# A change to a kernel

A Trainium2 kernel in Tile for eight cores. Each change is traced through the code before it is run; then its result is given, and at the end why.

## The inputs

From the reference program:

~~~python
kernel_name = 'mk_vit_tower_d1_tok_img1024_r4_b50127'
~~~

The reference program's inputs, by name, type and shape, before any split over the cores:

~~~text
x: bfloat16 [64, 3, 96, 96]
L0_tok_W: bfloat16 [256, 768]
L0_tok_b: bfloat16 [256]
L0_tok_class_token: bfloat16 [1, 1, 256]
L0_tok_pos_embedding: bfloat16 [1, 37, 256]
L0_attn_Wq: bfloat16 [256, 256]
L0_attn_bq: bfloat16 [256]
L0_attn_Wk: bfloat16 [256, 256]
L0_attn_bk: bfloat16 [256]
L0_attn_Wv: bfloat16 [256, 256]
L0_attn_bv: bfloat16 [256]
L0_attn_Wo: bfloat16 [256, 256]
L0_attn_bo: bfloat16 [256]
L0_attn_R: bfloat16 [16, 16]
L0_ffn_rms_w: bfloat16 [256]
L0_ffn_gate_w: bfloat16 [8, 256]
L0_ffn_W1: bfloat16 [8, 256, 1024]
L0_ffn_b1: bfloat16 [8, 1024]
L0_ffn_W2: bfloat16 [8, 1024, 256]
L0_ffn_b2: bfloat16 [8, 256]
~~~

## The kernel

This version passes the check below.

~~~python
import numpy as np
import ml_dtypes
import concourse.bass as bass
from concourse import mybir
from concourse.libnrt import ArmIdentity, get_dma_mask_from_physical
F32 = mybir.dt.float32
FR = mybir.dt.float32r
BF = mybir.dt.bfloat16
F16 = mybir.dt.float16
I32 = mybir.dt.int32
ALU = mybir.AluOpType
ACT = mybir.ActivationFunctionType
AX = mybir.AxisListType
ENG = mybir.EngineType
PSUM = bass.MemoryType.PSUM
NB = 8
S = 38
T = NB * S
GR = [(0, 3), (3, 3), (6, 2)]
E = 8
CAP = 296
def input_shard_spec():
    return {"x": (("core_a", "core_b", "hbm"), None, None, None)}
def _consts():
    bf = ml_dtypes.bfloat16
    i = np.arange(128)
    c1 = np.eye(128, dtype=np.float32).astype(bf)
    c = np.zeros((128, 4 * 128), np.float32)
    c[:, 0:128] = (i[:, None] // 16) == (i[None, :] // 16)
    c[:, 128:256] = i[:, None] < i[None, :]
    for t in range(114):
        n = t % S
        if n < 37:
            c[n, 256 + t] = 1
            c[37, 256 + t] = n > 0
            c[38, 256 + t] = n == 0
    c[0:16, 384:512] = np.arange(16)[:, None] == (i[None, :] % 16)
    f = np.zeros((128, 168), np.float32)
    for t in range(114):
        f[t, t // S] = (t % S) < 37
        f[t, 3] = (t % S) < 37
    f[:, 4] = 1e-5
    f[:, 5] = 1e-11
    f[:, 6] = 1e-8
    f[:, 7] = i
    f[:, 8] = i + 128
    f[:, 9] = i + 256
    for g, (_, nb) in enumerate(GR):
        f[:, 10 + g] = np.where((i < nb * S) & (i % S < 37), -1e20, 1e20)
    f[:, 16:144] = np.eye(128)
    f[:, 144:168] = np.arange(24) % 8 != 0
    iota = np.broadcast_to(np.arange(CAP, dtype=np.float16), (128, CAP)).copy()
    return c1, c.astype(bf), f, iota
def kernel(tc, ins, outs):
    nc = tc.nc
    out = outs[0]
    c1_d, c2_d, cf_d, io_d = _consts()
    c1_d = nc.inline_tensor(c1_d, name="c1_c")
    c2_d = nc.inline_tensor(c2_d, name="c2_c")
    cf_d = nc.inline_tensor(cf_d, name="cf_c")
    io_d = nc.inline_tensor(io_d, name="io_c")
    V, A, P, G = nc.vector, nc.scalar, nc.tensor, nc.gpsimd
    SP = nc.sync
    from contextlib import ExitStack
    st = ExitStack()
    with st:
        sb = st.enter_context(tc.tile_pool(name="sb", bufs=1))
        wk = st.enter_context(tc.tile_pool(name="wk", bufs=3))
        x = ins["x"]
        xsb = [sb.tile([72, 16 * 96], BF, name=f"x{g}", tag="x3", bufs=6) for g in range(2)]
        wt_sb = sb.tile([128, 2, 768], BF, name="wt_sb", tag="x3", bufs=6)
        wa = {n: sb.tile([128, 2, 256], BF, name=f"w{n}_sb") for n in "qkvo"}
        idt = sb.tile([128, 128], BF, name="idt")
        c2 = sb.tile([128, 512], BF, name="c2")
        cf = sb.tile([128, 168], F32, name="cf")
        iota = sb.tile([128, CAP], F16, name="iota")
        p39 = sb.tile([39, 256], BF, name="p39")
        b6 = sb.tile([6, 128], BF, name="b6")
        rms8 = sb.tile([8, 256], BF, name="rms8")
        r16 = sb.tile([16, 16], BF, name="r16")
        rows = sb.tile([1, 2, 256], BF, name="rows")
        gw = sb.tile([8, 256], BF, name="gw")
        b2 = sb.tile([8, 256], BF, name="b2")
        b1 = sb.tile([128, 1024], BF, name="b1")
        w1 = [sb.tile([128, 2, 1024], BF, name=f"w1_{e}") for e in range(E)]
        w2 = [sb.tile([128, 8, 256], BF, name=f"w2_{e}") for e in range(E)]
        def ldx(g):
            SP.dma_start(out=xsb[g][:], in_=x[4 * g:4 * g + 4].rearrange("b c (gh ph) w -> (b c gh) (ph w)", ph=16))
        def ldw(eng, n):
            eng.dma_start(out=wa[n][:], in_=ins[f"L0_attn_W{n}"][:, :].rearrange("(t p) k -> p t k", p=128))
        A.dma_start(out=idt[:], in_=c1_d[:, :])
        ldx(0)
        ldx(1)
        A.dma_start(out=wt_sb[:], in_=ins["L0_tok_W"][:, :].rearrange("(t p) k -> p t k", p=128))
        A.preload_act_table_set("natural_log_exp_and_others")
        SP.dma_start(out=c2[:], in_=c2_d[:, :])
        ldw(SP, "k")
        SP.dma_start(out=p39[0:37, :], in_=ins["L0_tok_pos_embedding"][0])
        ldw(SP, "q")
        SP.dma_start(out=cf[:], in_=cf_d[:, :])
        ldw(SP, "v")
        ldw(SP, "o")
        wz = sb.tile([128, 256], BF, name="wz")
        V.memset(wz[:], 0.0)
        G.dma_start(out=p39[37:38, :], in_=ins["L0_tok_b"][:].unsqueeze(0))
        G.dma_start(out=p39[38:39, :], in_=ins["L0_tok_class_token"][0])
        G.dma_start(out=b6[0:2, :], in_=ins["L0_attn_bq"][:].rearrange("(t p) -> t p", p=128))
        G.dma_start(out=b6[2:4, :], in_=ins["L0_attn_bk"][:].rearrange("(t p) -> t p", p=128))
        G.dma_start(out=r16[:], in_=ins["L0_attn_R"][:, :])
        G.dma_start(out=b6[4:6, :], in_=ins["L0_ffn_rms_w"][:].rearrange("(t p) -> t p", p=128))
        pt = sb.tile([128, 2, 3, T], BF, name="pt")
        ptz = pt[:].rearrange("p h c (b s) -> p (h c b) s", s=S)
        V.memset(ptz[:, :, 0:1], 0.0)
        V.memset(ptz[:, :, 37:38], 0.0)
        ones = sb.tile([128, 128], BF, name="ones")
        V.memset(ones[:], 1.0)
        onesf = sb.tile([128, 8], F32, name="onesf")
        V.memset(onesf[:], 1.0)
        G.dma_start(out=rows[:, 0, :], in_=ins["L0_attn_bv"][:].unsqueeze(0))
        G.dma_start(out=rows[:, 1, :], in_=ins["L0_attn_bo"][:].unsqueeze(0))
        G.dma_start(out=gw[:], in_=ins["L0_ffn_gate_w"][:, :])
        G.dma_start(out=rms8[:], in_=ins["L0_ffn_rms_w"][:].unsqueeze(0).to_broadcast([8, 256]))
        G.dma_start(out=iota[:], in_=io_d[:, :])
        G.dma_start(out=b2[:], in_=ins["L0_ffn_b2"][:, :])
        G.memset(b1[:], 0.0)
        G.dma_start(out=b1[0:8, :], in_=ins["L0_ffn_b1"][:, :])
        for e in range(E):
            SP.dma_start(out=w1[e][:], in_=ins["L0_ffn_W1"][e].rearrange("(t p) f -> p t f", p=128))
            SP.dma_start(out=w2[e][:], in_=ins["L0_ffn_W2"][e].rearrange("(t p) d -> p t d", p=128))
        idb = idt[:]
        blk = c2[:, 0:128]
        tri = c2[:, 128:256]
        e39 = c2[0:39, 256:384]
        rep = c2[0:16, 384:512]
        idf = cf[:, 16:144]
        bdn = sb.tile([128, 128], FR, name="bdn")
        bd1 = sb.tile([128, 128], FR, name="bd1")
        idr = sb.tile([128, 128], FR, name="idr")
        xh = sb.tile([128, 3, 256], BF, name="xh")
        G.tensor_scalar(bdn[:], blk, -1.0 / 32.0, None, op0=ALU.mult)
        G.tensor_copy(bd1[:], blk)
        G.memset(xh[96:128, 0:2, :], 0.0)
        G.memset(xh[64:128, 2, :], 0.0)
        G.tensor_copy(idr[:], idf)
        gc = sb.tile([8, 256], F32, name="gc")
        gm = sb.tile([8, 1], F32, name="gm")
        G.tensor_tensor(gc[:], gw[:], rms8[:], op=ALU.mult)
        V.tensor_reduce(gm[:], gc[:], axis=AX.X, op=ALU.add)
        G.tensor_scalar(gm[:], gm[:], 1.0 / 256, None, op0=ALU.mult)
        G.tensor_scalar(gc[:], gc[:], gm[:, 0:1], None, op0=ALU.subtract)
        h2 = sb.tile([128, 3, 256], F32, name="h2")
        G.memset(h2[96:128, 0:2, :], 0.0)
        G.memset(h2[64:128, 2, :], 0.0)
        psF = st.enter_context(tc.tile_pool(name="psF", bufs=1, space=PSUM))
        psA_cm = tc.tile_pool(name="psA", bufs=4, space=PSUM)
        psA = psA_cm.__enter__()
        def bank(shape, dt=F32):
            return psA.tile(shape, dt, tag="b", name="bank")
        hp0 = psF.tile([128, 256], F32, tag="f0", name="hp0")
        hp1 = psF.tile([128, 256], F32, tag="f1", name="hp1")
        hp2 = psF.tile([128, 256], F32, tag="f3", name="hp2")
        fill = psF.tile([128, 256], F32, tag="f2", name="fill")
        hps = [hp0[:], hp1[:], hp2[:]]
        def warm(n):
            for _ in range(n):
                P.matmul(fill[:], wz[:, 0:128], wz[:], start=True, stop=True)
        warm(12)
        wtT = sb.tile([128, 6, 256], BF, name="wtT", tag="x3", bufs=6)
        def xpose(g):
            xp = sb.tile([72, 6, 16, 16], BF, name=f"xp{g}", tag="x3", bufs=6)
            xv = xsb[g][:].rearrange("p (ph gw pw) -> p gw ph pw", ph=16, gw=6)
            V.tensor_copy(xp[:, 0:4], xv[:, 0:4])
            A.copy(xp[:, 4:6], xv[:, 4:6])
            for hh in range(2):
                tp = bank([128, 6, 72], BF)
                for gwi in range(6):
                    P.transpose(tp[:, gwi, :], xp[:, gwi, hh * 8:(hh + 1) * 8, :].rearrange("p a b -> p (a b)"), idb[0:72, 0:72])
                src = tp[:].rearrange("p gw (b c gh) -> p c b gh gw", b=4, c=3)
                dst = pt[:, hh].rearrange("p c (b s) -> p c b s", s=S)[:, :, 4 * g:4 * g + 4, 1:37].rearrange(
                    "p c b (gh gw) -> p c b gh gw", gh=6)
                for c in range(3):
                    if (c + hh) % 2 == 0:
                        V.tensor_copy(dst[:, c], src[:, c])
                    else:
                        A.copy(dst[:, c], src[:, c])
        def wpose(h):
            tp = bank([128, 3, 256], BF)
            for k in range(3):
                for t in range(2):
                    P.transpose(tp[:, k, t * 128:(t + 1) * 128], wt_sb[:, t, (h * 3 + k) * 128:(h * 3 + k + 1) * 128], idb)
            if h == 0:
                V.tensor_copy(wtT[:, h * 3:h * 3 + 3, :], tp[:])
            else:
                A.copy(wtT[:, h * 3:h * 3 + 3, :], tp[:])
        xpose(0)
        xpose(1)
        wpose(0)
        wpose(1)
        wT = {}
        def apose(n, eng):
            wT[n] = sb.tile([128, 2, 256], FR, name=f"wT{n}")
            tp = bank([128, 2, 256], BF)
            for k in range(2):
                for t in range(2):
                    P.transpose(tp[:, k, t * 128:(t + 1) * 128], wa[n][:, t, k * 128:(k + 1) * 128], idb)
            if eng is A:
                A.copy(wT[n][:], tp[:])
            else:
                V.tensor_copy(wT[n][:], tp[:])
        apose("k", A)
        apose("q", V)
        apose("v", A)
        apose("o", A)
        xlT = sb.tile([128, 2, T], FR, name="xlT")
        for g, (b0, nb) in enumerate(GR):
            m, t0 = nb * S, b0 * S
            hp = hps[g]
            P.matmul(hp[0:m, :], e39[:, 0:m], p39[:], start=True, stop=False)
            for hh in range(2):
                for c in range(3):
                    P.matmul(hp[0:m, :], pt[:, hh, c, t0:t0 + m], wtT[:, c * 2 + hh, :], start=False, stop=(hh == 1 and c == 2))
        xls = []
        mvs = []
        for g, (b0, nb) in enumerate(GR):
            m = nb * S
            s6 = wk.tile([128, 6], F32, name="l16")
            mv = wk.tile([128, 2], F32, name="l1mv")
            V.bn_stats(s6[0:m, :], hps[g][0:m, :])
            V.bn_aggr(mv[0:m, :], s6[0:m, :])
            mvs.append(mv)
            rs = wk.tile([128, 1], F32, name="rs")
            A.activation(rs[0:m], mv[0:m, 1:2], ACT.Ln, bias=cf[0:m, 4:5])
            A.activation(rs[0:m], rs[0:m], ACT.Exp, scale=-0.5)
            xl = wk.tile([128, 256], F32, name="xl")
            V.tensor_scalar(xl[0:m, :], hps[g][0:m, :], mv[0:m, 0:1], rs[0:m, 0:1], op0=ALU.subtract, op1=ALU.mult)
            xls.append(xl)
            if g == 0:
                mp = bank([128, 6], BF)
                P.transpose(mp[:], b6[:], idb[0:6, 0:6])
                bqk = sb.tile([128, 6], F32, name="bqk")
                V.tensor_copy(bqk[:], mp[:])
                rp = bank([128, 128])
                P.matmul(rp[:].rearrange("p (h d) -> p h d", h=8), rep, r16[:].unsqueeze(1).to_broadcast([16, 8, 16]), start=True, stop=True)
                bdr = sb.tile([128, 128], FR, name="bdr")
                V.scalar_tensor_tensor(bdr[:], rp[:], 0.25, blk, op0=ALU.mult, op1=ALU.mult)
        for g, (b0, nb) in enumerate(GR):
            m, t0 = nb * S, b0 * S
            tp = bank([128, 2, 128])
            for k in range(2):
                P.transpose(tp[:, k, 0:m], xls[g][0:m, k * 128:(k + 1) * 128], idf[0:m, 0:m])
            if g == 1:
                V.tensor_copy(xlT[:, :, t0:t0 + m], tp[:, :, 0:m])
            else:
                A.copy(xlT[:, :, t0:t0 + m], tp[:, :, 0:m])
        qk = {}
        def proj(n, bi):
            raw = sb.tile([128, 2, T], FR, name=f"{n}T", tag="q", bufs=4)
            sq = sb.tile([128, 2, T], FR, name=f"{n}sq", tag="q", bufs=4)
            for o in range(2):
                pq = bank([128, T])
                for k in range(2):
                    P.matmul(pq[:], wT[n][:, k, o * 128:(o + 1) * 128], xlT[:, k, :], start=(k == 0), stop=(k == 1))
                A.activation(sq[:, o, :], pq[:], ACT.Square, bias=bqk[:, bi + o:bi + o + 1])
                V.tensor_scalar(raw[:, o, :], pq[:], bqk[:, bi + o:bi + o + 1], None, op0=ALU.add)
            qk[n] = (raw, sq)
        kp = sb.tile([128, 3, 256], FR, name="kp")
        vs = sb.tile([128, 3, 256], F32, name="vs")
        vx = sb.tile([128, 3, 4, 256], FR, name="vx", tag="v12")
        qp = sb.tile([128, 2, T], FR, name="qp")
        zb = sb.tile([128, 2, T], F32, name="zb")
        proj("k", 2)
        for g, (b0, nb) in enumerate(GR):
            m, t0 = nb * S, b0 * S
            vv = bank([128, 256])
            P.matmul(vv[0:m, :], ones[0:1, 0:m], rows[:, 0, :], start=True, stop=False)
            for k in range(2):
                P.matmul(vv[0:m, :], xlT[:, k, t0:t0 + m], wT["v"][:, k, :], start=False, stop=(k == 1))
            A.copy(vs[0:m, g, :], vv[0:m, :])
            for b in range(nb):
                (G if (g, b) in ((0, 2), (1, 2)) else V).tensor_scalar(vx[0:m, g, b, :], vs[0:m, g, :], cf[0:m, b:b + 1], None, op0=ALU.mult)
        proj("q", 0)
        for g, (b0, nb) in enumerate(GR):
            m, t0 = nb * S, b0 * S
            kk = bank([128, 256])
            for o in range(2):
                P.matmul(kk[0:m, o * 128:(o + 1) * 128], qk["k"][0][:, o, t0:t0 + m], bdr[:], start=True, stop=False)
                P.matmul(kk[0:m, o * 128:(o + 1) * 128], qk["k"][1][:, o, t0:t0 + m], bdn[:], start=False, stop=True)
            A.activation(kp[0:m, g, :], kk[0:m, :], ACT.Exp)
        for o in range(2):
            pq = bank([128, T])
            P.matmul(pq[:], bdr[:], qk["q"][0][:, o, :], start=True, stop=False)
            P.matmul(pq[:], bdn[:], qk["q"][1][:, o, :], start=False, stop=True)
            A.activation(qp[:, o, :], pq[:], ACT.Exp)
        oT = sb.tile([128, 2, T], FR, name="oT")
        kvb = sb.tile([128, 2, NB, 128], FR, name="kvb", tag="t8", bufs=2)
        pks = {}
        for g, (b0, nb) in enumerate(GR):
            m = nb * S
            for o in range(2):
                pk = bank([128, nb, 128])
                P.matmul(pk[:], kp[0:m, g, o * 128:(o + 1) * 128], vx[0:m, g, 0:nb, o * 128:(o + 1) * 128], start=True, stop=True)
                V.tensor_tensor(kvb[:, o, b0:b0 + nb, :], pk[:], blk.unsqueeze(1).to_broadcast([128, nb, 128]), op=ALU.mult)
            if g == 0:
                for o in range(2):
                    pd = bank([128, T])
                    P.matmul(pd[:], bd1[:], qp[:, o, :], start=True, stop=True)
                    A.activation(zb[:, o, :], pd[:], ACT.Ln, bias=cf[:, 6:7])
                    A.activation(zb[:, o, :], zb[:, o, :], ACT.Exp, scale=-1.0)
            if g == 1:
                gp = bank([128, 2, 8])
                for k in range(2):
                    P.transpose(gp[:, k, :], gc[:, k * 128:(k + 1) * 128], idf[0:8, 0:8])
                gT = sb.tile([128, 2, 8], F32, name="gT")
                A.copy(gT[:], gp[:])
        po = [bank([128, T]) for _ in range(2)]
        for g, (b0, nb) in enumerate(GR):
            m, t0 = nb * S, b0 * S
            for o in range(2):
                for b in range(b0, b0 + nb):
                    P.matmul(po[o][:, b * S:(b + 1) * S], kvb[:, o, b, :], qp[:, o, b * S:(b + 1) * S], start=True, stop=True)
                V.tensor_tensor(oT[:, o, t0:t0 + m], po[o][:, t0:t0 + m], zb[:, o, t0:t0 + m], op=ALU.mult)
        for g, (b0, nb) in enumerate(GR):
            m, t0 = nb * S, b0 * S
            P.matmul(hps[g][0:m, :], ones[0:1, 0:m], rows[:, 1, :], start=False, stop=False, skip_group_check=True)
            for o in range(2):
                P.matmul(hps[g][0:m, :], oT[:, o, t0:t0 + m], wT["o"][:, o, :], start=False, stop=(o == 1), skip_group_check=True)
        lg = bank([128, 3, 9])
        mx = sb.tile([128, 3], F32, name="mx")
        eq = sb.tile([128, 3, 8], F32, name="eq")
        ohb = sb.tile([128, 3, 8], BF, name="ohb")
        oh9 = sb.tile([128, 3, 9], BF, name="oh9")
        ohi, ohx = oh9[:, :, 1:9], oh9[:, :, 0:8]
        G.memset(oh9[:], 0.0)
        sc = sb.tile([128, 3], F32, name="sc")
        G.memset(sc[:], 0.0)
        P.matmul(lg[:, :, 8], idf, cf[:, 10:13], start=True, stop=True)
        for g, (b0, nb) in enumerate(GR):
            m = nb * S
            A.copy(h2[0:m, g, :], hps[g][0:m, :])
            tp = bank([128, 2, 128])
            for k in range(2):
                P.transpose(tp[:, k, :], h2[:, g, k * 128:(k + 1) * 128], idf)
            xT = wk.tile([128, 2, 128], F32, name="xT")
            A.copy(xT[:], tp[:])
            for k in range(2):
                P.matmul(lg[:, g, 0:8], xT[:, k, :], gT[:, k, :], start=(k == 0), stop=(k == 1))
        V.tensor_reduce(mx[:], lg[:], axis=AX.X, op=ALU.max)
        V.tensor_tensor(eq[:], lg[:, :, 0:8], mx[:].unsqueeze(2).to_broadcast([128, 3, 8]), op=ALU.is_ge)
        for g in range(3):
            V.tensor_tensor_scan(oh9[:, g, 1:9], onesf[:], eq[:, g, :], 0.0, op0=ALU.mult, op1=ALU.max)
        V.tensor_tensor(ohb[:], ohi, ohx, op=ALU.subtract)
        cnt = bank([128, 8])
        for g in range(3):
            P.matmul(cnt[:], ones[:], ohb[:, g, :], start=(g == 0), stop=(g == 2))
        cum = bank([128, 4, 8])
        for g in range(3):
            for g2 in range(3):
                P.matmul(cum[:, g, :], ones[:], ohi[:, g2, :] if g2 < g else ohx[:, g2, :], start=(g2 == 0), stop=False)
            P.matmul(cum[:, g, :], tri, ohb[:, g, :], start=False, stop=True)
        for g2 in range(3):
            P.matmul(cum[:, 3, :], ones[:], ohx[:, g2, :], start=(g2 == 0), stop=(g2 == 2))
        regs = sb.tile([128, 16], I32, name="regs")
        V.tensor_scalar(regs[:, 0:8], cnt[:], 1.0, None, op0=ALU.max)
        lt = sb.tile([128, 3, 8], F32, name="lt")
        slot = sb.tile([128, 3], F32, name="slot")
        V.tensor_tensor(lt[:], cum[:, 0:3, :], ohb[:], op=ALU.mult)
        V.tensor_reduce(slot[:], lt[:], axis=AX.X, op=ALU.add)
        sl = sb.tile([128, 3, CAP], BF, name="sl")
        for g in range(3):
            V.tensor_scalar(sl[:, g, :], iota[:], slot[:, g:g + 1], cf[:, 3:4], op0=ALU.is_equal, op1=ALU.mult)
        V.tensor_copy(regs[:, 8:16], cum[:, 3, :])
        for g, (b0, nb) in enumerate(GR):
            m = nb * S
            s6 = wk.tile([128, 6], F32, name="l26")
            mv = wk.tile([128, 2], F32, name="l2mv")
            V.bn_stats(s6[0:m, :], hps[g][0:m, :])
            V.bn_aggr(mv[0:m, :], s6[0:m, :])
            A.activation(sc[0:m, g:g + 1], mv[0:m, 1:2], ACT.Ln, bias=cf[0:m, 5:6], scale=1.0 + 1e-6)
            A.activation(sc[0:m, g:g + 1], sc[0:m, g:g + 1], ACT.Exp, scale=-0.5)
            if g == 0:
                V.tensor_scalar(xh[0:m, g, :], hps[g][0:m, :], mv[0:m, 0:1], sc[0:m, g:g + 1], op0=ALU.subtract, op1=ALU.mult)
            else:
                nms = wk.tile([128, 1], F32, name="nms")
                V.scalar_tensor_tensor(nms[0:m], mv[0:m, 0:1], -1.0, sc[0:m, g:g + 1], op0=ALU.mult, op1=ALU.mult)
                A.activation(xh[0:m, g, :], hps[g][0:m, :], ACT.Identity, scale=sc[0:m, g:g + 1], bias=nms[0:m, 0:1])
        ld = sb.tile([128, 3, 9], F32, name="ld")
        ex = sb.tile([128, 3, 9], F32, name="ex")
        V.tensor_tensor(ld[:], lg[:], mx[:].unsqueeze(2).to_broadcast([128, 3, 9]), op=ALU.subtract)
        for g in range(3):
            A.activation(ex[:, g, :], ld[:, g, :], ACT.Exp, scale=sc[:, g:g + 1])
        tc.keep_in_program_order(A.preload_act_table_set("silu_and_others"))
        den = sb.tile([128, 3], F32, name="den")
        score = sb.tile([128, 3], F32, name="score")
        V.tensor_reduce(den[:], ex[:], axis=AX.X, op=ALU.add)
        V.reciprocal(score[:], den[:])
        xst = sb.tile([128, 2, 2 * CAP], BF, name="xst")
        G.memset(xst[:, :, CAP:], 0.0)
        for k in range(2):
            px = psF.tile([128, CAP], F32, tag=f"f{k}", name=f"px{k}")
            for g in range(3):
                P.matmul(px[:], xh[:, g, k * 128:(k + 1) * 128], sl[:, g, :], start=(g == 0), stop=(g == 2))
            if k == 0:
                A.activation(xst[:, k, 0:CAP], px[:], ACT.Copy, scale=bqk[:, 4:5])
            else:
                V.tensor_scalar(xst[:, k, 0:CAP], px[:], bqk[:, 5:6], None, op0=ALU.mult)
        slr = sb.tile([128, 3], FR, name="slr")
        V.tensor_copy(slr[:], slot[:])
        slT = sb.tile([128, 3, T], BF, name="slT")
        ohT = sb.tile([8, T], BF, name="ohT")
        warm(80)
        tps = psF.tile([128, T], F32, tag="f2", name="tps")
        tpo = psF.tile([8, T], BF, tag="f1", name="tpo")
        for g, (b0, nb) in enumerate(GR):
            m, t0 = nb * S, b0 * S
            P.matmul(tps[:, t0:t0 + m], slr[0:m, g:g + 1].to_broadcast([m, 128]), idr[0:m, 0:m], start=True, stop=True)
            P.transpose(tpo[:, t0:t0 + m], ohb[0:m, g, :], idb[0:m, 0:m])
        psA_cm.__exit__(None, None, None)
        psB_cm = tc.tile_pool(name="psB", bufs=1, space=PSUM, reuse_waits="tile")
        psB = psB_cm.__enter__()
        hpt = [psB.tile([128, 2, 512], F32, name=f"hp{i}") for i in range(2)]
        yp = [psF.tile([128, 512], F32, tag="f3", name="yp0"), psF.tile([128, 512], F32, tag="f0", name="yp1")]
        for d in range(2):
            P.matmul(yp[d][:, 0:256], wz[:, 0:128], wz[:], start=True, stop=True)
            P.matmul(yp[d][:, 256:CAP], wz[:, 0:128], wz[:, 0:CAP - 256], start=True, stop=True)
        ys = sb.tile([128, 2, CAP * 2], BF, name="ys")
        _, stv = nc.values_load_multi_w_load_instructions(regs[0:1, 8:16], engines=[ENG.DVE], min_val=0, max_val=CAP,
                                                          skip_runtime_bounds_check_because="prefix sums of counts that add up to CAP")
        _, cnts = nc.values_load_multi_w_load_instructions(regs[0:1, 0:8], engines=[ENG.PE, ENG.Activation], min_val=1, max_val=CAP,
                                                           skip_runtime_bounds_check_because="counts of at most CAP tokens, clamped to 1 from below")
        shP = [P.shape_register(e) for e in range(E)]
        shB = [P.shape_register(E + e) for e in range(E)]
        shA = [A.shape_register(e) for e in range(E)]
        xs = [sb.tile([128, 2, CAP], BF, name=f"xs{e}", tag="x3" if e < 6 else "q", bufs=6 if e < 6 else 4) for e in range(E)]
        hs = [sb.tile([128, 8, 512], BF, name=f"hs{i}", tag="t8", bufs=2) for i in range(2)]
        def pick(e):
            V.tensor_copy(xs[e][:], xst[:, :, bass.ds(stv[e], CAP) if e else slice(0, CAP)])
        def up(e):
            P.move_shape([shP[e], shB[e]], [[(1, cnts[e])], [(0, cnts[e])]])
            A.move_shape([shA[e]], [[(1, cnts[e]), (512, 2)]])
            for jj in range(4):
                hp = hpt[jj % 2]
                for j2 in range(2):
                    j = jj * 2 + j2
                    o = hp[:, j2, 0:CAP].shape_from_register(shP[e])
                    P.matmul(o, b1[:, j * 128:(j + 1) * 128], idt[:, e:e + 1].to_broadcast([128, CAP]).shape_from_register(shB[e]), start=True, stop=False)
                    for k in range(2):
                        P.matmul(o, w1[e][:, k, j * 128:(j + 1) * 128], xs[e][:, k, :].shape_from_register(shP[e]), start=False, stop=(k == 1))
                A.activation(hs[e % 2][:, jj * 2:jj * 2 + 2, :].shape_from_register(shA[e]),
                             hp[:].shape_from_register(shA[e]), ACT.Silu)
        def down(e):
            for d in range(2):
                for j in range(8):
                    P.matmul(yp[d][:, 0:CAP].shape_from_register(shP[e]), w2[e][:, j, d * 128:(d + 1) * 128],
                             hs[e % 2][:, j, 0:CAP].shape_from_register(shP[e]), start=(j == 0), stop=(j == 7))
                V.tensor_copy(ys[:, d, bass.ds(stv[e], CAP) if e else slice(0, CAP)], yp[d][:, 0:CAP])
        for e in range(E):
            pick(e)
        for i in range(3):
            V.tensor_scalar(slT[:, i, :], tps[:], cf[:, 7 + i:8 + i], None, op0=ALU.is_equal)
        V.tensor_copy(ohT[:], tpo[:])
        up(0)
        for e in range(E):
            if e + 1 < E:
                up(e + 1)
            down(e)
        psB_cm.__exit__(None, None, None)
        psC = st.enter_context(tc.tile_pool(name="psC", bufs=2, space=PSUM, reuse_waits="tile"))
        KT = [(0, 128), (128, 128), (256, 40)]
        yt = sb.tile([128, 3, 256], BF, name="yt")
        for i, (k0, kn) in enumerate(KT):
            tp = psC.tile([128, 256], BF, tag="t", name="tpy")
            for d in range(2):
                P.transpose(tp[0:kn, d * 128:(d + 1) * 128], ys[:, d, k0:k0 + kn], idb)
            if i == 1:
                V.tensor_copy(yt[0:kn, i, :], tp[0:kn, :])
            else:
                A.copy(yt[0:kn, i, :], tp[0:kn, :])
        res = sb.tile([128, 3, 256], BF, name="res")
        G.memset(res[:], 0.0)
        for g, (b0, nb) in enumerate(GR):
            m, t0 = nb * S, b0 * S
            py = psC.tile([128, 256], F32, tag="p", name="py")
            P.matmul(py[0:m, :], ohT[:, t0:t0 + m], b2[:], start=True, stop=False)
            for i, (k0, kn) in enumerate(KT):
                P.matmul(py[0:m, :], slT[0:kn, i, t0:t0 + m], yt[0:kn, i, :], start=False, stop=(i == 2))
            V.scalar_tensor_tensor(res[0:m, g, :], py[0:m, :], score[0:m, g:g + 1], h2[0:m, g, :], op0=ALU.mult, op1=ALU.add)
        every = sb.tile([128, 3, 8, 256], BF, name="every", tag="v12")
        G.memset(every[:], 0.0)
        with tc.collective(replica_groups=[list(range(8))], shared_outs=[every[:]], sems=3) as cc:
            by_logical = {ArmIdentity(k, n=128).logical: ArmIdentity(k, n=128).pa for k in range(128)}
            for arm in tc.SwitchCoreId([ENG.Pool], n=128):
                r = arm.logical % 8
                base = arm.logical - r
                pas = [by_logical[base + i] for i in range(8)]
                for g in range(3):
                    cc.remote_dma(every[:, g, r, :], res[:, g, :], remote_sem=cc.sems[g], pid=pas[0].pnc, routing_id=pas[0].rid,
                                  dma_engine_mask=get_dma_mask_from_physical(arm.pa.phys, pas[0].phys))
                if r == 0:
                    total = sum(bin(get_dma_mask_from_physical(p.phys, pas[0].phys)).count("1") for p in pas)
                    for g in range(3):
                        cc.wait_inc(cc.sems[g], total, acquire=[every[:, g]])
        ov = out[:, :, :].rearrange("(r b) n d -> n r b d", r=8)
        for b in range(NB):
            g, bl = b // 3, b % 3
            (nc.sync if b % 2 else nc.scalar).dma_start(out=ov[:, :, b, :], in_=every[bl * S:bl * S + 37, g, :, :])
~~~

## The check

Each version is built for the chip and then run in the instruction-level simulator with its race detector on. The run must end, and the outputs must be finite and agree with the reference within bounds. A version can fail by a data race, a semaphore race, a deadlock, NaN or inf, wrong values, a read of memory that it has not written, or a refusal by the build. The simulator fills memory that was never written with NaN and refuses most reads of bytes that still belong to an earlier tile. Tile gives a tile its slot at its first write; tiles of one tag take their slots in the order in which the code first writes them, while other ready work may be reordered; a deadlock over slots is found when the kernel is built. The race detector takes semaphore waits and drains, with what follows from them, as order. Queue order serves between TensorE's matmuls and transposes, except in the row-tile case below; on another engine it does not order a compute instruction's write after an earlier compute instruction's read, whatever the distance. It also counts as data races, when nothing orders them, two engines on one PSUM bank and 32-partition quadrant, reads included; two matmuls from different row tiles of one tiling mode into one bank and quadrant; and two Pool instructions in which different Q7 cores both read or both write the same 16 partitions, the cores being counted from each operand's start partition. A wait on an engine's compute instruction covers its earlier compute instructions. Most reads of SBUF or PSUM bytes last written under another tensor's name are refused, padding included.

## Change 1, to the kernel above

~~~diff
--- before.py
+++ after.py
@@ -81,7 +81,7 @@
         rows = sb.tile([1, 2, 256], BF, name="rows")
         gw = sb.tile([8, 256], BF, name="gw")
         b2 = sb.tile([8, 256], BF, name="b2")
-        b1 = sb.tile([128, 1024], BF, name="b1")
+        b1 = sb.tile([8, 1024], BF, name="b1")
         w1 = [sb.tile([128, 2, 1024], BF, name=f"w1_{e}") for e in range(E)]
         w2 = [sb.tile([128, 8, 256], BF, name=f"w2_{e}") for e in range(E)]
         def ldx(g):
@@ -122,8 +122,7 @@
         G.dma_start(out=rms8[:], in_=ins["L0_ffn_rms_w"][:].unsqueeze(0).to_broadcast([8, 256]))
         G.dma_start(out=iota[:], in_=io_d[:, :])
         G.dma_start(out=b2[:], in_=ins["L0_ffn_b2"][:, :])
-        G.memset(b1[:], 0.0)
-        G.dma_start(out=b1[0:8, :], in_=ins["L0_ffn_b1"][:, :])
+        G.dma_start(out=b1[:], in_=ins["L0_ffn_b1"][:, :])
         for e in range(E):
             SP.dma_start(out=w1[e][:], in_=ins["L0_ffn_W1"][e].rearrange("(t p) f -> p t f", p=128))
             SP.dma_start(out=w2[e][:], in_=ins["L0_ffn_W2"][e].rearrange("(t p) d -> p t d", p=128))
@@ -161,16 +160,16 @@
         hp2 = psF.tile([128, 256], F32, tag="f3", name="hp2")
         fill = psF.tile([128, 256], F32, tag="f2", name="fill")
         hps = [hp0[:], hp1[:], hp2[:]]
-        def warm(n):
+        def warm(n, n_=256):
             for _ in range(n):
-                P.matmul(fill[:], wz[:, 0:128], wz[:], start=True, stop=True)
+                P.matmul(fill[:, 0:n_], wz[:, 0:128], wz[:, 0:n_], start=True, stop=True)
         warm(12)
         wtT = sb.tile([128, 6, 256], BF, name="wtT", tag="x3", bufs=6)
         def xpose(g):
             xp = sb.tile([72, 6, 16, 16], BF, name=f"xp{g}", tag="x3", bufs=6)
             xv = xsb[g][:].rearrange("p (ph gw pw) -> p gw ph pw", ph=16, gw=6)
-            V.tensor_copy(xp[:, 0:4], xv[:, 0:4])
-            A.copy(xp[:, 4:6], xv[:, 4:6])
+            V.tensor_copy(xp[:, 0:3], xv[:, 0:3])
+            V.tensor_copy(xp[:, 3:6], xv[:, 3:6])
             for hh in range(2):
                 tp = bank([128, 6, 72], BF)
                 for gwi in range(6):
@@ -179,7 +178,7 @@
                 dst = pt[:, hh].rearrange("p c (b s) -> p c b s", s=S)[:, :, 4 * g:4 * g + 4, 1:37].rearrange(
                     "p c b (gh gw) -> p c b gh gw", gh=6)
                 for c in range(3):
-                    if (c + hh) % 2 == 0:
+                    if c == 1:
                         V.tensor_copy(dst[:, c], src[:, c])
                     else:
                         A.copy(dst[:, c], src[:, c])
@@ -211,6 +210,16 @@
         apose("q", V)
         apose("v", A)
         apose("o", A)
+        mp = bank([128, 6], BF)
+        P.transpose(mp[:], b6[:], idb[0:6, 0:6])
+        bqk = sb.tile([128, 6], F32, name="bqk")
+        A.copy(bqk[:], mp[:])
+        rp = bank([128, 128])
+        P.matmul(rp[:].rearrange("p (h d) -> p h d", h=8), rep, r16[:].unsqueeze(1).to_broadcast([16, 8, 16]), start=True, stop=True)
+        rps = sb.tile([128, 128], F32, name="rps")
+        A.activation(rps[:], rp[:], ACT.Copy, scale=0.25)
+        bdr = sb.tile([128, 128], FR, name="bdr")
+        G.tensor_tensor(bdr[:], rps[:], blk, op=ALU.mult)
         xlT = sb.tile([128, 2, T], FR, name="xlT")
         for g, (b0, nb) in enumerate(GR):
             m, t0 = nb * S, b0 * S
@@ -234,15 +243,6 @@
             xl = wk.tile([128, 256], F32, name="xl")
             V.tensor_scalar(xl[0:m, :], hps[g][0:m, :], mv[0:m, 0:1], rs[0:m, 0:1], op0=ALU.subtract, op1=ALU.mult)
             xls.append(xl)
-            if g == 0:
-                mp = bank([128, 6], BF)
-                P.transpose(mp[:], b6[:], idb[0:6, 0:6])
-                bqk = sb.tile([128, 6], F32, name="bqk")
-                V.tensor_copy(bqk[:], mp[:])
-                rp = bank([128, 128])
-                P.matmul(rp[:].rearrange("p (h d) -> p h d", h=8), rep, r16[:].unsqueeze(1).to_broadcast([16, 8, 16]), start=True, stop=True)
-                bdr = sb.tile([128, 128], FR, name="bdr")
-                V.scalar_tensor_tensor(bdr[:], rp[:], 0.25, blk, op0=ALU.mult, op1=ALU.mult)
         for g, (b0, nb) in enumerate(GR):
             m, t0 = nb * S, b0 * S
             tp = bank([128, 2, 128])
@@ -310,15 +310,20 @@
                 gp = bank([128, 2, 8])
                 for k in range(2):
                     P.transpose(gp[:, k, :], gc[:, k * 128:(k + 1) * 128], idf[0:8, 0:8])
+                bp = bank([128, 8, 8], BF)
+                for j in range(8):
+                    P.transpose(bp[:, j, :], b1[:, j * 128:(j + 1) * 128], idb[0:8, 0:8])
+                b1T = sb.tile([128, 8, 8], F32, name="b1T")
+                A.copy(b1T[:], bp[:])
                 gT = sb.tile([128, 2, 8], F32, name="gT")
                 A.copy(gT[:], gp[:])
-        po = [bank([128, T]) for _ in range(2)]
-        for g, (b0, nb) in enumerate(GR):
-            m, t0 = nb * S, b0 * S
+        for g, (b0, nb) in enumerate(GR):
+            m, t0 = nb * S, b0 * S
+            po = bank([128, 2, 128])
             for o in range(2):
-                for b in range(b0, b0 + nb):
-                    P.matmul(po[o][:, b * S:(b + 1) * S], kvb[:, o, b, :], qp[:, o, b * S:(b + 1) * S], start=True, stop=True)
-                V.tensor_tensor(oT[:, o, t0:t0 + m], po[o][:, t0:t0 + m], zb[:, o, t0:t0 + m], op=ALU.mult)
+                for b in range(nb):
+                    P.matmul(po[:, o, b * S:(b + 1) * S], kvb[:, o, b0 + b, :], qp[:, o, (b0 + b) * S:(b0 + b + 1) * S], start=True, stop=True)
+            V.tensor_tensor(oT[:, :, t0:t0 + m], po[:, :, 0:m], zb[:, :, t0:t0 + m], op=ALU.mult)
         for g, (b0, nb) in enumerate(GR):
             m, t0 = nb * S, b0 * S
             P.matmul(hps[g][0:m, :], ones[0:1, 0:m], rows[:, 1, :], start=False, stop=False, skip_group_check=True)
@@ -361,6 +366,8 @@
             P.matmul(cum[:, 3, :], ones[:], ohx[:, g2, :], start=(g2 == 0), stop=(g2 == 2))
         regs = sb.tile([128, 16], I32, name="regs")
         V.tensor_scalar(regs[:, 0:8], cnt[:], 1.0, None, op0=ALU.max)
+        _, cnts = nc.values_load_multi_w_load_instructions(regs[0:1, 0:8], engines=[ENG.PE, ENG.Activation], min_val=1, max_val=CAP,
+                                                           skip_runtime_bounds_check_because="counts of at most CAP tokens, clamped to 1 from below")
         lt = sb.tile([128, 3, 8], F32, name="lt")
         slot = sb.tile([128, 3], F32, name="slot")
         V.tensor_tensor(lt[:], cum[:, 0:3, :], ohb[:], op=ALU.mult)
@@ -369,6 +376,8 @@
         for g in range(3):
             V.tensor_scalar(sl[:, g, :], iota[:], slot[:, g:g + 1], cf[:, 3:4], op0=ALU.is_equal, op1=ALU.mult)
         V.tensor_copy(regs[:, 8:16], cum[:, 3, :])
+        _, stv = nc.values_load_multi_w_load_instructions(regs[0:1, 8:16], engines=[ENG.DVE], min_val=0, max_val=CAP,
+                                                          skip_runtime_bounds_check_because="prefix sums of counts that add up to CAP")
         for g, (b0, nb) in enumerate(GR):
             m = nb * S
             s6 = wk.tile([128, 6], F32, name="l26")
@@ -396,7 +405,7 @@
         xst = sb.tile([128, 2, 2 * CAP], BF, name="xst")
         G.memset(xst[:, :, CAP:], 0.0)
         for k in range(2):
-            px = psF.tile([128, CAP], F32, tag=f"f{k}", name=f"px{k}")
+            px = psF.tile([128, CAP], F32, tag="f3" if k else "f0", name=f"px{k}")
             for g in range(3):
                 P.matmul(px[:], xh[:, g, k * 128:(k + 1) * 128], sl[:, g, :], start=(g == 0), stop=(g == 2))
             if k == 0:
@@ -407,7 +416,7 @@
         V.tensor_copy(slr[:], slot[:])
         slT = sb.tile([128, 3, T], BF, name="slT")
         ohT = sb.tile([8, T], BF, name="ohT")
-        warm(80)
+        warm(60, 128)
         tps = psF.tile([128, T], F32, tag="f2", name="tps")
         tpo = psF.tile([8, T], BF, tag="f1", name="tpo")
         for g, (b0, nb) in enumerate(GR):
@@ -417,36 +426,25 @@
         psA_cm.__exit__(None, None, None)
         psB_cm = tc.tile_pool(name="psB", bufs=1, space=PSUM, reuse_waits="tile")
         psB = psB_cm.__enter__()
-        hpt = [psB.tile([128, 2, 512], F32, name=f"hp{i}") for i in range(2)]
+        hpt = [psB.tile([128, 512], F32, name=f"hpt{i}") for i in range(4)]
         yp = [psF.tile([128, 512], F32, tag="f3", name="yp0"), psF.tile([128, 512], F32, tag="f0", name="yp1")]
-        for d in range(2):
-            P.matmul(yp[d][:, 0:256], wz[:, 0:128], wz[:], start=True, stop=True)
-            P.matmul(yp[d][:, 256:CAP], wz[:, 0:128], wz[:, 0:CAP - 256], start=True, stop=True)
         ys = sb.tile([128, 2, CAP * 2], BF, name="ys")
-        _, stv = nc.values_load_multi_w_load_instructions(regs[0:1, 8:16], engines=[ENG.DVE], min_val=0, max_val=CAP,
-                                                          skip_runtime_bounds_check_because="prefix sums of counts that add up to CAP")
-        _, cnts = nc.values_load_multi_w_load_instructions(regs[0:1, 0:8], engines=[ENG.PE, ENG.Activation], min_val=1, max_val=CAP,
-                                                           skip_runtime_bounds_check_because="counts of at most CAP tokens, clamped to 1 from below")
         shP = [P.shape_register(e) for e in range(E)]
-        shB = [P.shape_register(E + e) for e in range(E)]
         shA = [A.shape_register(e) for e in range(E)]
         xs = [sb.tile([128, 2, CAP], BF, name=f"xs{e}", tag="x3" if e < 6 else "q", bufs=6 if e < 6 else 4) for e in range(E)]
         hs = [sb.tile([128, 8, 512], BF, name=f"hs{i}", tag="t8", bufs=2) for i in range(2)]
         def pick(e):
             V.tensor_copy(xs[e][:], xst[:, :, bass.ds(stv[e], CAP) if e else slice(0, CAP)])
         def up(e):
-            P.move_shape([shP[e], shB[e]], [[(1, cnts[e])], [(0, cnts[e])]])
-            A.move_shape([shA[e]], [[(1, cnts[e]), (512, 2)]])
-            for jj in range(4):
-                hp = hpt[jj % 2]
-                for j2 in range(2):
-                    j = jj * 2 + j2
-                    o = hp[:, j2, 0:CAP].shape_from_register(shP[e])
-                    P.matmul(o, b1[:, j * 128:(j + 1) * 128], idt[:, e:e + 1].to_broadcast([128, CAP]).shape_from_register(shB[e]), start=True, stop=False)
-                    for k in range(2):
-                        P.matmul(o, w1[e][:, k, j * 128:(j + 1) * 128], xs[e][:, k, :].shape_from_register(shP[e]), start=False, stop=(k == 1))
-                A.activation(hs[e % 2][:, jj * 2:jj * 2 + 2, :].shape_from_register(shA[e]),
-                             hp[:].shape_from_register(shA[e]), ACT.Silu)
+            P.move_shape([shP[e]], [[(1, cnts[e])]])
+            A.move_shape([shA[e]], [[(1, cnts[e])]])
+            for j in range(8):
+                hp = hpt[j % 4]
+                for k in range(2):
+                    P.matmul(hp[:, 0:CAP].shape_from_register(shP[e]), w1[e][:, k, j * 128:(j + 1) * 128],
+                             xs[e][:, k, :].shape_from_register(shP[e]), start=(k == 0), stop=(k == 1))
+                A.activation(hs[e % 2][:, j, 0:CAP].shape_from_register(shA[e]), hp[:, 0:CAP].shape_from_register(shA[e]),
+                             ACT.Silu, bias=b1T[:, j, e:e + 1])
         def down(e):
             for d in range(2):
                 for j in range(8):
@@ -467,23 +465,24 @@
         psC = st.enter_context(tc.tile_pool(name="psC", bufs=2, space=PSUM, reuse_waits="tile"))
         KT = [(0, 128), (128, 128), (256, 40)]
         yt = sb.tile([128, 3, 256], BF, name="yt")
+        res = sb.tile([128, 3, 256], BF, name="res")
+        G.memset(res[:], 0.0)
+        pys = [psF.tile([128, 256], F32, tag="f2", name="py2") if g == 2 else psC.tile([128, 256], F32, tag="p", name="py") for g in range(3)]
+        for g, (b0, nb) in enumerate(GR):
+            P.matmul(pys[g][0:nb * S, :], ohT[:, b0 * S:(b0 + nb) * S], b2[:], start=True, stop=False)
         for i, (k0, kn) in enumerate(KT):
-            tp = psC.tile([128, 256], BF, tag="t", name="tpy")
+            tp = psF.tile([128, 256], BF, tag="f1", name="tpy2") if i == 2 else psC.tile([128, 256], BF, tag="t", name="tpy")
             for d in range(2):
                 P.transpose(tp[0:kn, d * 128:(d + 1) * 128], ys[:, d, k0:k0 + kn], idb)
             if i == 1:
                 V.tensor_copy(yt[0:kn, i, :], tp[0:kn, :])
             else:
                 A.copy(yt[0:kn, i, :], tp[0:kn, :])
-        res = sb.tile([128, 3, 256], BF, name="res")
-        G.memset(res[:], 0.0)
-        for g, (b0, nb) in enumerate(GR):
-            m, t0 = nb * S, b0 * S
-            py = psC.tile([128, 256], F32, tag="p", name="py")
-            P.matmul(py[0:m, :], ohT[:, t0:t0 + m], b2[:], start=True, stop=False)
+        for g, (b0, nb) in enumerate(GR):
+            m, t0 = nb * S, b0 * S
             for i, (k0, kn) in enumerate(KT):
-                P.matmul(py[0:m, :], slT[0:kn, i, t0:t0 + m], yt[0:kn, i, :], start=False, stop=(i == 2))
-            V.scalar_tensor_tensor(res[0:m, g, :], py[0:m, :], score[0:m, g:g + 1], h2[0:m, g, :], op0=ALU.mult, op1=ALU.add)
+                P.matmul(pys[g][0:m, :], slT[0:kn, i, t0:t0 + m], yt[0:kn, i, :], start=False, stop=(i == 2))
+            V.scalar_tensor_tensor(res[0:m, g, :], pys[g][0:m, :], score[0:m, g:g + 1], h2[0:m, g, :], op0=ALU.mult, op1=ALU.add)
         every = sb.tile([128, 3, 8, 256], BF, name="every", tag="v12")
         G.memset(every[:], 0.0)
         with tc.collective(replica_groups=[list(range(8))], shared_outs=[every[:]], sems=3) as cc:
~~~

### Trace

1. Hunks in order.
- `b1` shrinks to `[8, 1024]`, and its zeroing memset goes.
- `warm` gets a width.
- `xpose` puts both `xp` copies on the Vector engine and reassigns the `dst` copies.
- `mp`, `bqk`, `rp` and `bdr` move ahead of `xlT`, with a new `rps` and a Pool multiply.
- `bp` and `b1T` are new; they transpose `b1` in the `g == 1` branch.
- `po` becomes one bank `[128, 2, 128]` per group.
- The two register loads move up beside the writes of `regs`.
- `px` moves from tags f0/f1 to f0/f3.
- `warm(80)` becomes `warm(60, 128)`.
- `hpt` becomes four one-bank tiles.
- The matmuls that zeroed `yp` are removed.
- `shB` is removed, and the bias moves into the Silu.
- The tail's `py` and `tpy` tiles are reordered, with extra tiles in f2 and f1.

2. `b1`. Are any of its bytes read unwritten? The DMA `out=b1[:]` fills all 8 partitions. The only reader is now `P.transpose(bp[:, j, :], b1[:, j * 128:(j + 1) * 128], idb[0:8, 0:8])`: input `[8, 128]`, output `[128, 8]` in BF. Trip j=0 writes columns 0–7, j=3 columns 24–31, j=7 columns 56–63. Each run is even in length and starts at 16j bytes, a 4-byte boundary, so the paired-slot writes that the Trainium skill describes in "PSUM — Partial Sum Buffer" land at their own addresses. `A.copy(b1T[:], bp[:])` reads 64 written columns.

3. `xpose` and `warm`. `xp[:, 0:3]` and `xp[:, 3:6]` cover all six columns of patches. For each hh, c runs over 0, 1, 2, so `dst` is still covered whole by the two engines. `warm(12)` keeps the 256 default; `warm(60, 128)` writes `fill[:, 0:128]` of a tile that nobody reads.

4. `bdr`. Is the Pool multiply legal? `rps` is an SBUF tile written from `rp` by ScalarE with scale 0.25, and `blk` is SBUF too, so Pool touches no PSUM. The output dtype FR matches what Pool already writes for `bdn`. `bqk` is written by `A.copy(bqk[:], mp[:])` before `proj` uses it. `mp` and `rp` come from psA, four slots, each with one writer and one reader, and both are freed long before `lg`. The numbers are unchanged: rp × 0.25 × blk.

5. `po`. Group 0 has m = 114: b=0 writes columns 0–37, b=1 38–75, b=2 76–113 of each half. Group 2 has nb = 2 and m = 76, with `b0 + b` = 6, 7 into `kvb` and columns 228–303 of `qp`. The read `po[:, :, 0:m]` names only written columns, and `128 * 2 * 4` = 1024 bytes fits one bank. Every matmul starts and stops by itself, so clearing the bank's bits harms no open group. Slots: `gp`, `bp`, two `pk` of group 2, then three `po`; each has a reader already queued, so the rotation of four moves on.

6. Register loads. `regs[0:1, 0:8]` is loaded after `V.tensor_scalar(regs[:, 0:8], ...)`, and 8:16 after `V.tensor_copy(regs[:, 8:16], ...)`. The producers precede the loads in the code, so Tile gives them the dependency.

7. Banks of psF, tag by tag in first-write order:
- f0: `hp0`, `px0`, `yp1`.
- f1: `hp1`, `tpo`, `tpy2`.
- f2: `fill`, `tps`, `py2`.
- f3: `hp2`, `px1`, `yp0`.

Can `px1` wait on itself? `hp2`'s last readers are the statistics, the `h2` copy and the `xh` activation, all ahead of `px1`, so no cycle. psF takes 4 banks and `hpt` takes 4 × 2048 bytes, the other 4. After psB closes, psC takes two tags × 2 = 4 banks. The total stays at 8.

8. `up`. `P.move_shape([shP[e]], [[(1, cnts[e])]])` sets the width cnts[e]; the two matmuls write that many columns of `hpt[j % 4]`, and the Silu reads the same count through `shA[e]`. j=0 uses hpt0, j=4 returns to it after the Silu of j=0, and j=7 uses hpt3. No column beyond cnts[e] is read, and `hs[...]` is read by `down` at the same width. The bias `b1T[:, j, e:e + 1]` is `[128, 1]` in F32: element [p, j, e] holds b1[e, 128j + p], the right value.

9. `down`. What does the evacuation read? The matmul writes `yp[d][:, 0:CAP].shape_from_register(shP[e])`, that is columns 0 to cnts[e]−1. The copy is `V.tensor_copy(ys[:, d, ...], yp[d][:, 0:CAP])`, with no shape register: all 296 columns every time. In the earlier text the removed loop filled columns 0–255 and 256–295 of `yp[d]` under that name before any expert ran.

Now the first write to `yp[0]` is the matmul of `down(0)`, d=0, at width cnts[0]. Unless expert 0 receives all 296 routed tokens, columns cnts[0]–295 have never been written as `yp0`. With counts spread near 37, about 259 columns are involved. Later experts cannot help, since they run after the read.

10. Does the retagging of `px` close this? `px1` in f3 and `px0` in f0 are `[128, CAP]` and their matmuls write all 296 columns, so the bank holds finite numbers there, not NaN. On silicon the surplus would be overwritten in `ys` by the next expert's copy at `stv[e]`, or land at columns 296 and up, which the tail never reads (`ys[:, d, k0:k0 + kn]` ends at 296). So the numbers would come out right.

The check is stricter: bytes last written under `px1` belong to another tensor, and `yp0` is a different tile from a new `psF.tile` call. A read of them under `yp0` is refused. The first matmul's `start=True` clears bits over the bank but writes no data past its own columns, as the Trainium skill states in "PSUM — Partial Sum Buffer", so it does not make those columns `yp0`'s either.

11. Tail. `pys[0]` and `pys[1]` take the two "p" slots, and `py2` takes f2 after `tps` was read by the `slT` compares. The b2 matmuls open three groups in three banks, and the `slT` matmuls later add with `start=False`; no other `start=True` lands in those banks between. `tpy` takes the two "t" slots and f1, after `tpo` went to `ohT`. `yt[0:kn]` is read at the kn written. Nothing found here.

12. Weighing. Steps 2 to 8 and 11 show no ordering, space or value fault. Step 9 meets a full-width read of `yp[0]` whose tail columns last belonged to `px1`; it occurs at the first `down(0)` on every schedule, unless one expert takes every token. The stale bytes are finite, so NaN is not expected. The forecast is a refused read of another tile's bytes at `V.tensor_copy(ys[...], yp[d][:, 0:CAP])`.

Verdict before the run: it reads memory that it has not written, or goes out of bounds (chance of passing: 5 in 100).

### Result

The version read memory that it had not written, or went out of bounds.

~~~text
concourse.bass_interp.WorkerFailure: Worker process crashed during simulation: 1 (exit code 1), 2 (exit code 1), 3 (exit code 1), 4 (exit code 1), 5 (exit code 1), 6 (exit code 1), 7 (exit code 1), 8 (exit code 1)
Worker 1 raised RuntimeError: Attempt to read data for psum tensor yp0_773 (id: 59) accessed memory that's potentially conflicting with
- px1_688 (line 408, id: 52)
(The other workers' errors are in this exception's `raised`, and on stderr.)
~~~

## Trying a fix

Steps 9 and 10 found this: the message's yp0 is `yp[0]`, read over all 296 columns in `down(0)`, and px1 is the f3 tile whose bytes remain past cnts[0]. Both `yp` tiles need a full-width first write, so the removed loop has to return.

~~~diff
--- before.py
+++ after.py
@@ -429,4 +429,7 @@
         hpt = [psB.tile([128, 512], F32, name=f"hpt{i}") for i in range(4)]
         yp = [psF.tile([128, 512], F32, tag="f3", name="yp0"), psF.tile([128, 512], F32, tag="f0", name="yp1")]
+        for d in range(2):
+            P.matmul(yp[d][:, 0:256], wz[:, 0:128], wz[:], start=True, stop=True)
+            P.matmul(yp[d][:, 256:CAP], wz[:, 0:128], wz[:, 0:CAP - 256], start=True, stop=True)
         ys = sb.tile([128, 2, CAP * 2], BF, name="ys")
         shP = [P.shape_register(e) for e in range(E)]
~~~

The two matmuls per tile write columns 0 to 255 and 256 to 295 under the names yp0 and yp1, so every full-width copy reads its own tile. They wait for the copies out of `px1` and `px0`, which precede them and need nothing from the experts, so no cycle forms. PSUM stays at 8 banks. The remaining risk is a fault later in the new tail, or in the Silu with its bias, that the crash hid. Chance of passing: 88 in 100.

The patched version passed the check.

The patched version passed, which confirms that a full-width first write under each `yp` name is enough; it was not run on a chip. The patch cures the fault by giving up one part of the change, the removal of the filling matmuls. The return of the loop is one remedy, not a necessity as the try says: a copy in `down` narrowed to the written columns would also read only its own tile's bytes. That was not tried; it would need the counts loaded on the Vector engine too. The other hunks passed together, none tested alone.

## Why change 1 failed

The rule that decides the case is the check's own: most reads of bytes last written under another tensor's name are refused, this copy's among them, whatever finite number they hold. Before the change the filling matmuls wrote 256 + 40 = 296 columns under the new name, so the full-width copy in `down(0)` was safe for any `cnts[0]`.

On a chip only the checker would object (not run): the surplus is finite, later experts overwrite it in `ys` from `stv[e]`, and the rest lands at columns 296 and up, which `KT` never reads.

The trace in hindsight. Steps 9 and 10 decided it, and both hold: 9 for the widths, 10 for the earlier owner and for keeping refusal apart from NaN. Step 12's exception is too loose: it must be expert 0 that takes every token, as step 9 says, since any other expert taking them all would leave `cnts[0]` at 1. The result settles that the first `start=True` matmul does not make the whole bank the new tile's. The pass bears out the trace's other findings: the `po` slots, the moved register loads, the bias through `b1T` and the tail's tiles.

To carry over. When a change removes an initial fill of a PSUM tile, compare the columns its register-shaped matmuls write with the columns its readers take, and look up which tile last held that tag's slot.
